# A change to a kernel

A Trainium2 kernel in raw Bass. Each change is traced through the code before it is run; then its result is given, and at the end why.

## The inputs

From the reference program:

~~~python
kernel_name = 'mk_adaln_d1_jaxref_r8_cd9d0f'
~~~

The reference program's inputs, by name, type and shape:

~~~text
L0_attn_x: float32 [1, 1024, 256]
L0_attn_W_to_kv: float32 [64, 256]
L0_attn_W_compress: float32 [32, 64]
L0_attn_ln_gamma: float32 [32]
L0_attn_ln_beta: float32 [32]
L0_attn_W_q_comp: float32 [32, 32]
L0_attn_W_kv_comp: float32 [64, 32]
L0_attn_W_comp2lat: float32 [64, 32]
L0_attn_W_out_res: float32 [256, 64]
L0_attn_b_out_res: float32 [256]
L0_ffn_gate_W_packed: int32 [2048, 128]
L0_ffn_gate_scales: float32 [2048, 8]
L0_ffn_up_W_packed: int32 [2048, 128]
L0_ffn_up_scales: float32 [2048, 8]
L0_ffn_down_W_packed: int32 [256, 1024]
L0_ffn_down_scales: float32 [256, 64]
L0_c: float32 [1, 256]
L0_wmod: float32 [256, 1536]
~~~

## The kernel

This version passes the check below. Parts that the changes do not touch are left out, as marked.

~~~python
from contextlib import ExitStack
import numpy as np
import concourse.bass as bass
from concourse import mybir
from concourse.alu_op_type import AluOpType as ALU
ACT = mybir.ActivationFunctionType
AX_X = mybir.AxisListType.X
F32 = mybir.dt.float32
F32R = mybir.dt.float32r
F16 = mybir.dt.float16
BF16 = mybir.dt.bfloat16
I32 = mybir.dt.int32
P = 128
T, D = 1024, 256
DLAT, DC = 64, 32
FF = 2048
TILES = T // P
HALF = 512
HT = HALF // P
KT = D // P
GROUPS = FF // (2 * P)
UNITS = 2 * GROUPS
WORDS = 3 * 2 * P
BLOCK = 32
REP = BLOCK // 2
EPS = 1e-5
SCALE = float(1.0 / np.sqrt(np.float32(DC)))
RSQRT_SEED = float(0x5F3759DF)
FP16_BIAS = 2.0 ** 14
C_ID, C_SELQ, C_SELK, C_MASK, C_MASKT, C_QM = 0, P, 2 * P, 3 * P, 4 * P, 5 * P
C_KM, C_OM, C_WM, C_N = C_QM + 1, C_QM + 2, C_QM + 3, C_QM + 4
A_KV, A_OUT, A_LAT, A_CMP, A_N = 0, D, 2 * D, 2 * D + 4 * DC, 2 * D + 5 * DC
QK = 3 * DC
OW = D + 2
B_QK, B_V, B_GAMMA, B_BETA, B_N = 0, 4 * DC, 5 * DC, 5 * DC + 1, 5 * DC + 2
SA, CA, GA, SB, CB, GB = range(6)
M_SA, M_CA, M_SB, M_CB, M_N = 0, 2, 4, 6, 8
RING = 3
N_LN1, N_LNC, N_LN2 = 0, 2, 4
DECODE_STEPS = 7
EARLY = 2
POOL_UNITS = 2 * (GROUPS - 1)
STEPS_AT_START = 11
H0_BLOCK = 4
H1_UNIT = 12
def build_block(nc, x, wmod, c_col, attn64, attn32, b_out, consts, rope, packed, scales, out):
    with ExitStack() as ctx:
        def sb(name, shape, dt=F32):
            return ctx.enter_context(nc.sbuf_tensor(name, shape, dt))
        def sem(name):
            return ctx.enter_context(nc.semaphore(name))
        ps = ctx.enter_context(nc.psum_tensor("ps", [P, 8, 512], F32))
        MODA_B, GA_B, WC_B, WO_B = 4, 5, 6, 7
        GATE, UP, Y = 0, 1, 2
# ... lines 55 to 68 left out
        mods = sb("mods", [P, M_N])
# ... lines 70 to 76 left out
        WOS = sb("WOS", [P, OW], F32R)
# ... lines 78 to 86 left out
        xn = sb("xn", [P, 2, HT, D])
        xnT = sb("xnT", [P, KT, HALF])
        hfull = xnT
# ... lines 90 to 94 left out
        QS = sb("QS", [P, 2, HALF], F32R)
        KS = sb("KS", [P, T], F32R)
        VS = sb("VS", [P, TILES, 2, P], F32R)
# ... lines 98 to 100 left out
        PF = sb("PF", [P, RING, HALF])
        PH = sb("PH", [P, RING, HALF], F32R)
        PL = sb("PL", [P, RING, HALF], F32R)
        o_hi = sb("o_hi", [P, HALF], F32R)
        OS = sb("OS", [P, HALF], F32R)
        H = sb("H", [P, 2, 2, 2, HALF], F32R)
        dec_a = sb("dec_a", [P, WORDS], I32)
        dec_b = sb("dec_b", [P, WORDS], I32)
        WS = sb("WS", [P, 2, 2, 2, 3, 2 * P], F32R)
# ... lines 110 to 113 left out
        IS = sb("IS", [P, 2, 2, HALF], F32R)
        ident = cst[:, C_ID:C_ID + P]
        x_in = [sem("x_in0"), sem("x_in1")]
        c_in, a64_in, a32_in, cst_in, bout_in, rope_in = sem("c_in"), sem("a64_in"), sem("a32_in"), sem("cst_in"), sem("bout_in"), sem("rope_in")
# ... lines 118 to 136 left out
        wcm_ready = sem("wcm_ready")
        wo_ready = sem("wo_ready")
        gab_ready = sem("gab_ready")
# ... lines 140 to 142 left out
        x1n_ready = sem("x1n_ready")
        x2n_ready = sem("x2n_ready")
        t1_done = sem("t1_done")
        t1_ready = sem("t1_ready")
        t2_done = sem("t2_done")
        c_done = sem("c_done")
# ... lines 149 to 160 left out
        s_done = sem("s_done")
        s_max = sem("s_max")
# ... lines 163 to 173 left out
        x1_ready = sem("x1_ready")
        h_full = sem("h_full")
        h_hi = sem("h_hi")
        h_lo = sem("h_lo")
# ... lines 178 to 186 left out
        def bank(b, n=512, p0=0, p1=P):
            return ps[p0:p1, b, 0:n]
        def wgroup(g):
            return wbuf[:, g].rearrange("p e (m n) -> p e m n", m=3)
        def pieces(h):
            return [(j, c0, min(c0 + 512, P * (HT * h + j + 1)))
                    for j in range(HT) for c0 in range(0, P * (HT * h + j + 1), 512)]
        def low_maker(k):
            pool = k >= HT and k % 2
            return p_lo[pool], len([j for j in range(k + 1) if (j >= HT and j % 2) == pool])
        def probs_low(engine, h, first, last):
            for b, k in blocks(h)[first:last]:
                c0 = first_col(h, b)
                engine.wait_ge(p_full, k + 1)
                engine.wait_ge(p_hi, k + 1)
                if k >= RING:
                    engine.wait_ge(pv_done, k - RING + 1)
                engine.tensor_tensor(PL[:, k % RING, c0:], PF[:, k % RING, c0:], PH[:, k % RING, c0:].bitcast(F32),
                                     ALU.subtract).then_inc(low_maker(k)[0], 1)
        def first_col(h, b):
            return max(0, P * (b - HT * h))
        def blocks(h):
            return [(b, b + HT * h) for b in range(HT * (h + 1))]
        def all_blocks(h):
            return sum(len(blocks(g)) for g in range(h + 1))
        def v_views(h):
            v_ps = bank(4 * h + 1, HT * DC).rearrange("p (j d) -> p j d", j=HT).unsqueeze(2).to_broadcast([P, HT, 3, DC])
            return v_ps, [VS[:, HT * h:HT * (h + 1), a, 0:QK].rearrange("p j (r d) -> p j r d", r=3) for a in range(2)]
        def inter_low(engine, n, b, later=True):
            engine.wait_ge(inter_done, n + 1)
            engine.wait_ge(i_hi, n + 1)
            if later:
                engine.wait_ge(down_done, n - 1)
            engine.tensor_tensor(IS[:, b, 1, :], inter[:, b, :], IS[:, b, 0, :].bitcast(F32),
                                 ALU.subtract).then_inc(i_lo, 1)
        def unit_banks(n):
            return (Y, Y + 1) if isinstance(n, int) and n == 1 else (GATE, UP)
        block = ctx.enter_context(nc.Block())
        @block.sync
        def _(sp):
            sp.dma_start(xres[:, 0:HT, :], x_d[:, 0:HT, :]).then_inc(x_in[0], 16)
            sp.dma_start(cst[:], consts).then_inc(cst_in, 16)
            sp.dma_start(wmod_sb[:, :, 0:2 * D], wmod_d[:, :, 0:2 * D]).then_inc(wmod_in[0], 16)
            sp.dma_start(xres[:, HT:, :], x_d[:, HT:, :]).then_inc(x_in[1], 16)
# ... lines 231 to 242 left out
        def _(act):
            act.dma_start(c_sb[:], c_col).then_inc(c_in, 16)
            act.dma_start(a64[:], attn64).then_inc(a64_in, 16)
            act.dma_start(a32[:], attn32).then_inc(a32_in, 16)
            act.dma_start(bout_sb[:], b_out.unsqueeze(0).to_broadcast([P, D])).then_inc(bout_in, 16)
            act.wait_ge(c_in, 16)
            act.activation(silu_t[:, 0, :], c_sb[:], ACT.Exp, scale=-1.0).then_inc(silu_exp, 1)
            def norm1_out(h):
                act.wait_ge(t1_done, h + 1)
                if h == 1:
                    act.wait_ge(c_done, 1)
                for k in range(KT):
                    act.activation(xnT[:, k, :], bank(4 * h + k), ACT.Copy).then_inc(t1_ready, 1)
            def qk_high(h):
                act.wait_ge(sel_done, h + 1)
                if h == 1:
                    act.wait_ge(qk_ready, 2)
                for j in range(2):
                    act.activation(qk_h[:, j, :], bank(4 * h + 2 + j), ACT.Copy).then_inc(qk_hi, 1)
            def v_high(h):
                act.wait_ge(qkv_done, h + 1)
                v_ps, (v_hi, _) = v_views(h)
                act.activation(v_hi, v_ps, ACT.Copy).then_inc(v_hi_ready, 1)
            def max_rows(h):
                act.wait_ge(m_done, h + 1)
                act.activation(QS[QK:P, h, :], bank(4 * h + 3, HALF, QK, P), ACT.Copy, scale=1.0 / DC).then_inc(m_ready, 1)
            def exps(h, first, last):
                for b, k in blocks(h)[first:last]:
                    c0 = first_col(h, b)
                    act.wait_ge(st_done, k + 1)
                    if k >= RING:
                        act.wait_ge(*low_maker(k - RING))
                        act.wait_ge(pv_done, k - RING + 1)
                    src = ps[:, 4 * h + b % 3, c0:HALF]
                    act.activation(PF[:, k % RING, c0:], src, ACT.Exp, scale=SCALE).then_inc(p_full, 1)
                    act.activation(PH[:, k % RING, c0:], src, ACT.Exp, scale=SCALE).then_inc(p_hi, 1)
            def out_high(h):
                act.wait_ge(pv_done, all_blocks(h))
                if h == 1:
                    act.wait_ge(o_ready, 1)
                act.activation(o_hi[:], bank(4 * h + 3), ACT.Copy).then_inc(o_hi_ready, 1)
            def stage_h(h, parts):
                act.wait_ge(t2_done, h + 1)
                act.wait_ge(modb_ready, 2)
                act.wait_ge(c_done, 2)
                if h == 1:
                    act.wait_ge(h_lo, 2)
                for e in parts:
                    act.activation(hfull[:, e, :], bank(4 * h + e), ACT.Identity, bias=mods[:, M_SB + e:M_SB + e + 1],
                                   scale=mods[:, M_CB + e:M_CB + e + 1]).then_inc(h_full, 1)
                for e in parts:
                    act.wait_ge(h_full, 2 * h + e + 1)
                    act.activation(H[:, h, 0, e, :], hfull[:, e, :], ACT.Copy).then_inc(h_hi, 1)
            def split_gu(G, g, static=True):
                if static and G < GROUPS:
                    act.wait_ge(dec_done, G + 1)
                if not static or G >= 2:
                    act.wait_ge(up_done, 2 * G - 2)
                par = G % 2 if static else g[1]
                src = wgroup(g if static else g[0])
                act.activation(WS[:, par, 0, :, 0:2, :], src[:, :, 0:2, :], ACT.Copy).then_inc(wgu_hi, 1)
            def split_d(G, g, static=True):
                if not static or G >= 2:
                    act.wait_ge(down_done, 2 * G - 2)
                par = G % 2 if static else g[1]
                src = wgroup(g if static else g[0])
                act.activation(WS[:, par, 0, :, 2, :], src[:, :, 2, :], ACT.Copy).then_inc(wd_hi, 1)
            def gelu(n, b, later=True):
                act.wait_ge(gate_done, n + 1)
                if later:
                    act.wait_ge(inter_done, n - 1)
                act.activation(gel[:, b, :], bank(unit_banks(n)[0]), ACT.Gelu_apprx_tanh).then_inc(gelu_done, 1)
            def inter_hi(n, b, later=True):
                act.wait_ge(inter_done, n + 1)
                if later:
                    act.wait_ge(down_done, n - 1)
                act.activation(IS[:, b, 0, :], inter[:, b, :], ACT.Copy).then_inc(i_hi, 1)
            norm1_out(0)
            v_high(0)
# ... lines 322 to 325 left out
            act.wait_ge(gb_done, 1)
            act.activation(gb_b[:], bank(WO_B, D), ACT.Copy).then_inc(gb_out, 1)
            out_high(0)
            v_high(1)
            split_gu(0, 0)
            split_d(0, 0)
            qk_high(1)
            max_rows(1)
            exps(1, 0, H0_BLOCK)
            stage_h(0, (0, 1))
            exps(1, H0_BLOCK, 2 * HT - 1)
            split_gu(1, 1)
            exps(1, 2 * HT - 1, 2 * HT)
            split_d(1, 1)
            for n in range(UNITS + 2):
                G = n // 2 + 1
                if n % 2 == 0 and G > 1:
                    split_gu(G, G % GROUPS)
                gelu(n, n % 2, n >= 2)
                if n == 0:
                    out_high(1)
                inter_hi(n, n % 2, n >= 2)
                if n % 2 and G > 1:
                    split_d(G, G % GROUPS)
                if n in (H1_UNIT, H1_UNIT + 1):
                    stage_h(1, (n - H1_UNIT,))
            with act.Fori(0, 3) as it:
                for j in range(4):
                    k = 2 + j // 2
                    if j % 2 == 0:
                        split_gu(2 * it + (GROUPS + k), (2 * it + k, k % 2), static=False)
                    n = 4 * it + (UNITS + 2 + j)
                    gelu(n, j % 2)
                    inter_hi(n, j % 2)
                    if j % 2:
                        split_d(2 * it + (GROUPS + k), (2 * it + k, k % 2), static=False)
            for n in range(2 * UNITS - 2, 2 * UNITS):
                gelu(n, n % 2)
                inter_hi(n, n % 2)
        @block.gpsimd
        def _(pool):
            pool.memset(idle[:], 0.0).then_inc(idle_ready, 1)
            for q, (dst, value) in enumerate(((power[:], -0.5), (KS[QK:P, :].bitcast(F32), 1.0),
# ... lines 369 to 371 left out
                if q:
                    pool.wait_ge(ones_ready, q)
                pool.memset(dst, value).then_inc(ones_ready, 1)
            pool.wait_ge(ones_ready, 6)
            def rsqrt(k):
                pool.wait_ge(var_ready[k], 1)
                pool.tensor_tensor(rstd[:, k, :], var[:, k, :], power[:], ALU.pow).then_inc(rstd_ready[k], 1)
            def add_bias(h):
                pool.wait_ge(gab_ready, 1)
                pool.wait_ge(x1n_ready, HT * (h + 1))
                for j in range(HT):
                    xt = xres[:, HT * h + j, :]
                    last = pool.tensor_tensor(xt, xt, gab[:], ALU.add)
                last.then_inc(xres_ready, 1)
            pool.wait_ge(a64_in, 16)
            pool.tensor_tensor(wsum[:], a64[:, A_KV:A_KV + D], a64[:, A_OUT:A_OUT + D], ALU.add).then_inc(wsum_ready, 1)
            rsqrt(N_LN1)
            pool.wait_ge(cst_in, 16)
            pool.tensor_copy(identb[:], ident).then_inc(bf_ready, 1)
            pool.tensor_copy(maskb[:].rearrange("p m n -> p (m n)"), cst[:, C_MASK:C_MASK + 2 * P]).then_inc(bf_ready, 1)
            rsqrt(N_LN1 + 1)
# ... lines 393 to 396 left out
            def low_gu(G, par, g):
                pool.wait_ge(wgu_hi, G + 1)
                pool.tensor_tensor(WS[:, par, 1, :, 0:2, :], wgroup(g)[:, :, 0:2, :],
                                   WS[:, par, 0, :, 0:2, :].bitcast(F32), ALU.subtract).then_inc(wgu_lo, 1)
            def low_d(G, par, g):
                pool.wait_ge(wd_hi, G + 1)
                pool.tensor_tensor(WS[:, par, 1, :, 2, :], wgroup(g)[:, :, 2, :],
                                   WS[:, par, 0, :, 2, :].bitcast(F32), ALU.subtract).then_inc(wd_lo, 1)
# ... lines 405 to 411 left out
            for n in range(POOL_UNITS):
                G = n // 2 + 1
# ... lines 414 to 425 left out
        def _(dve):
            steps = [0]
            def link(ins):
                steps[0] += 1
                ins.then_inc(chain, 1)
                dve.wait_ge(chain, steps[0])
            def layer_stats(h, k):
                tiles = range(HT * h, HT * (h + 1))
                for i in tiles:
                    dve.bn_stats(stats[:, i, :], xres[:, i, :]).then_inc(chain, 1)
                    steps[0] += 1
                dve.wait_ge(chain, steps[0])
                for i in tiles:
                    dve.bn_aggr(mv[:, i, :], stats[:, i, :]).then_inc(chain, 1)
                    steps[0] += 1
                dve.wait_ge(chain, steps[0])
                dve.tensor_scalar(var[:, k, :], mv[:, HT * h:HT * (h + 1), 1], EPS, None, ALU.add).then_inc(var_ready[k], 1)
            def stats1(h):
                dve.wait_ge(x_in[h], 16)
                layer_stats(h, N_LN1 + h)
            def norm1(h):
                dve.wait_ge(rstd_ready[N_LN1 + h], 1)
                for j in range(HT):
                    i = HT * h + j
                    dve.tensor_scalar(xn[:, h, j, :], xres[:, i, :], mv[:, i, 0:1], rstd[:, N_LN1 + h, j:j + 1],
                                      ALU.subtract, ALU.mult).then_inc(x1n_ready, 1)
            def stats2(h):
                dve.wait_ge(x1_ready, HT * (h + 1))
                layer_stats(h, N_LN2 + h)
            def norm2(h, tiles):
                dve.wait_ge(rstd_ready[N_LN2 + h], 1)
                for j in tiles:
                    i = HT * h + j
                    dve.tensor_scalar(xn[:, h, j, :].rearrange("p (e k) -> p e k", e=2),
                                      xres[:, i, :].rearrange("p (k e) -> p e k", e=2),
                                      mv[:, i, 0:1], rstd[:, N_LN2 + h, j:j + 1],
                                      ALU.subtract, ALU.mult).then_inc(x2n_ready, 1)
            def compress(h):
                dve.wait_ge(c_done, h + 1)
                link(dve.tensor_tensor(cc[:, h], bank(4 * h + 2, HT * DC).rearrange("p (j d) -> p j d", j=HT),
                                       cbias[:].unsqueeze(1).to_broadcast([P, HT, DC]), ALU.add))
                link(dve.tensor_tensor(csq[:, h], cc[:, h], cc[:, h], ALU.mult))
                link(dve.tensor_reduce(var[:, N_LNC + h, :], csq[:, h], AX_X, ALU.add))
                dve.tensor_scalar(var[:, N_LNC + h, :], var[:, N_LNC + h, :], 1.0 / DC, EPS,
                                  ALU.mult, ALU.add).then_inc(var_ready[N_LNC + h], 1)
            def normc(h):
                dve.wait_ge(rstd_ready[N_LNC + h], 1)
                dve.tensor_tensor(csq[:, h], cc[:, h], rstd[:, N_LNC + h, :].unsqueeze(2).to_broadcast([P, HT, DC]),
                                  ALU.mult).then_inc(chat_ready, 1)
            def gamma_beta(h):
                dve.wait_ge(cht_done, h + 1)
                dve.wait_ge(a32_in, 16)
                if h == 1:
                    dve.wait_ge(qkv_done, 1)
                dve.tensor_scalar(chT[:], bank(4 * h + 3, HALF, 0, DC), a32[:, B_GAMMA:B_GAMMA + 1],
                                  a32[:, B_BETA:B_BETA + 1], ALU.mult, ALU.add).then_inc(cht_ready, 1)
            def rotate(h):
                dve.wait_ge(qk_done, h + 1)
                dve.wait_ge(rope_in, 16)
                if h == 1:
                    dve.wait_ge(sel_done, 1)
                dve.tensor_tensor(prod[:], bank(4 * h), rope_sb[:, HALF * h:HALF * (h + 1)], ALU.mult).then_inc(prod_ready, 1)
            def split_v(h):
                v_ps, (v_hi, v_lo) = v_views(h)
                dve.wait_ge(v_hi_ready, h + 1)
                dve.tensor_tensor(v_lo, v_ps, v_hi.bitcast(F32), ALU.subtract).then_inc(v_ready, 1)
            def split_qk(h):
                dst = (QS[0:QK, h, :], KS[0:QK, HALF * h:HALF * (h + 1)])
                for j in range(2):
                    dve.wait_ge(qk_hi, 2 * h + j + 1)
                    dve.scalar_tensor_tensor(dst[j], qk_h[0:QK, j, :].bitcast(F32), cst[0:QK, C_QM + j:C_QM + j + 1],
                                             bank(4 * h + 2 + j, HALF, 0, QK), ALU.mult, ALU.add).then_inc(qk_ready, 1)
            def row_max(h, first, last):
                base = len(pieces(0)) * h
                for q in range(first, last):
                    j, c0, c1 = pieces(h)[q]
                    dst = nmax_p[:, j, c0 // 512:c0 // 512 + 1] if h else nmax[:, j:j + 1]
                    dve.wait_ge(s_done, base + q + 1)
                    dve.tensor_reduce(dst, bank(4 * h + q % 3, c1 - c0), AX_X, ALU.max, negate=True).then_inc(s_max, 1)
                if h and last == len(pieces(h)):
                    dve.wait_ge(s_max, base + last)
                    dve.tensor_reduce(nmax[:, HT:], nmax_p[:], AX_X, ALU.min).then_inc(nm_ready, 1)
            def out_stack(h):
                dve.wait_ge(o_hi_ready, h + 1)
                if h == 1:
                    dve.wait_ge(ao_done, HT)
                dve.scalar_tensor_tensor(OS[:], o_hi[:].bitcast(F32), cst[:, C_OM:C_OM + 1], bank(4 * h + 3),
                                         ALU.mult, ALU.add).then_inc(o_ready, 1)
            def residual1(h, tiles):
                dve.wait_ge(xres_ready, h + 1)
                for j in tiles:
                    i = HT * h + j
                    dve.wait_ge(ao_done, i + 1)
                    link(dve.reciprocal(rden[:, i:i + 1], ps[:, 4 * h + j, D:D + 1]))
                    dve.scalar_tensor_tensor(xres[:, i, :], ps[:, 4 * h + j, 0:D], rden[:, i:i + 1], xres[:, i, :],
                                             ALU.mult, ALU.add).then_inc(x1_ready, 1)
            def h_low(h, parts):
                for e in parts:
                    dve.wait_ge(h_hi, 2 * h + e + 1)
                    dve.tensor_tensor(H[:, h, 1, e, :], hfull[:, e, :], H[:, h, 0, e, :].bitcast(F32),
                                      ALU.subtract).then_inc(h_lo, 1)
            def decode(g, first=0, last=DECODE_STEPS):
                bits = wbuf[:, g, 0, :].bitcast(I32)
                vals = dec_a[:].bitcast(F16).rearrange("p (n e) -> p n e", e=2)
                if first == 0:
                    dve.wait_ge(grp_in[g], 32)
                    if g:
                        dve.wait_ge(dec_done, g)
                for s in range(first, last):
                    if s:
                        dve.wait_ge(chain, steps[0])
                    steps[0] += s < DECODE_STEPS - 1
                    if s == 0:
                        dve.tensor_scalar(dec_a[:], bits, 0xFF, None, ALU.bitwise_and).then_inc(chain, 1)
                    elif s == 1:
                        dve.tensor_scalar(dec_b[:], dec_a[:], 4097.0, None, ALU.mult).then_inc(chain, 1)
                    elif s == 2:
                        dve.tensor_scalar(dec_a[:], dec_b[:], 0x70007, 9, ALU.bitwise_and,
                                          ALU.logical_shift_left).then_inc(chain, 1)
                    elif s == 3:
                        dve.tensor_scalar(dec_b[:], dec_b[:], 0x80008, 12, ALU.bitwise_and,
                                          ALU.logical_shift_left).then_inc(chain, 1)
                    elif s == 4:
                        dve.tensor_tensor(dec_a[:], dec_a[:], dec_b[:], ALU.bitwise_or).then_inc(chain, 1)
                    elif s == 5:
                        dve.scalar_tensor_tensor(wbuf[:, g, 0, :], vals[:, :, 0], FP16_BIAS, wbuf[:, g, 1, :],
                                                 ALU.mult, ALU.mult).then_inc(chain, 1)
                    else:
                        dve.scalar_tensor_tensor(wbuf[:, g, 1, :], vals[:, :, 1], FP16_BIAS, wbuf[:, g, 1, :],
                                                 ALU.mult, ALU.mult).then_inc(dec_done, 1)
            def decode_more(first, last):
                for s in range(first, min(last, DECODE_STEPS * (GROUPS - EARLY))):
                    decode(EARLY + s // DECODE_STEPS, s % DECODE_STEPS, s % DECODE_STEPS + 1)
            def steps_before(n):
                return STEPS_AT_START + n if n <= 3 else STEPS_AT_START + 3 + 7 * (n - 3) // 2
            def inter_full(n, b, later=True):
                dve.wait_ge(up_done, n + 1)
                dve.wait_ge(gelu_done, n + 1)
                if later:
                    dve.wait_ge(i_hi, n - 1)
                    dve.wait_ge(i_lo, n - 1)
                dve.tensor_tensor(inter[:, b, :], bank(unit_banks(n)[1]), gel[:, b, :], ALU.mult).then_inc(inter_done, 1)
            def scale_out(h):
                for j in range(HT):
                    if j < 2:
                        dve.wait_ge(half_done, h + 1)
                    else:
                        dve.wait_ge(down_done, UNITS * (h + 1))
                    src = ps[:, Y + j // 2, D * (j % 2):D * (j % 2 + 1)]
                    dve.tensor_tensor(ys[:, j, :], src, gb_b[:], ALU.mult).then_inc(ys_ready, 1)
                    if h == 1 and j:
                        residual2(h, j - 1)
            def residual2(h, j):
                xt = xres[:, HT * h + j, :]
                dve.wait_ge(ys_ready, HT * h + j + 1)
                dve.tensor_tensor(xt, ys[:, j, :], xt, ALU.add).then_inc(y_ready, 1)
            stats1(0)
            dve.wait_ge(silu_exp, 1)
            link(dve.tensor_scalar(silu_t[:, 1, :], silu_t[:, 0, :], 1.0, None, ALU.add))
            link(dve.reciprocal(silu_t[:, 2, :], silu_t[:, 1, :]))
            dve.tensor_tensor(silu[:], c_sb[:], silu_t[:, 2, :], ALU.mult).then_inc(silu_ready, 1)
            norm1(0)
            dve.wait_ge(wc_done, 1)
            wc_ps = bank(WC_B, KT * DC).rearrange("p (k d) -> p k d", k=KT)
            link(dve.tensor_reduce(wc_mean[:], wc_ps, AX_X, ALU.add))
            link(dve.tensor_scalar(wc_mean[:], wc_mean[:], 1.0 / DC, None, ALU.mult))
            link(dve.tensor_tensor(wcc[:], wc_ps, wc_mean[:].unsqueeze(2).to_broadcast([P, KT, DC]), ALU.subtract))
            stats1(1)
            dve.wait_ge(moda_done, 1)
            dve.tensor_copy(mods[:, M_SA:M_SA + KT], bank(MODA_B)[:, M_SA:M_SA + KT]).then_inc(sa_ready, 1)
            link(dve.tensor_scalar(mods[:, M_CA:M_CA + KT], bank(MODA_B)[:, M_CA:M_CA + KT], 1.0, None, ALU.add))
            for k in range(KT):
                dve.tensor_scalar(wcm[:, k, :], wcc[:, k, :], mods[:, M_CA + k:M_CA + k + 1], None,
                                  ALU.mult).then_inc(wcm_ready, 1)
            def gate_floor(dst, src, tmp):
                link(dve.tensor_scalar(tmp[:, 0, :], src, 0.0, 2.0, ALU.is_ge, ALU.mult))
                link(dve.tensor_scalar(tmp[:, 0, :], tmp[:, 0, :], -1.0, None, ALU.add))
                link(dve.tensor_tensor(tmp[:, 1, :], src, tmp[:, 0, :], ALU.mult))
                link(dve.scalar_tensor_tensor(dst, tmp[:, 1, :], 0.25, tmp[:, 0, :], ALU.max, ALU.mult))
            dve.wait_ge(bias_done, 1)
            link(dve.tensor_copy(cbias[:], bank(WC_B)[:, 64:64 + DC]))
            norm1(1)
            compress(0)
            decode(0, 0, 2)
            normc(0)
            decode(0, 2, 4)
            gamma_beta(0)
            decode(0, 4, 5)
            rotate(0)
            dve.wait_ge(ga_done, 1)
            gate_floor(ga_b[:], bank(GA_B, D), ga_t)
            dve.wait_ge(bout_in, 16)
            dve.tensor_tensor(gab[:], ga_b[:], bout_sb[:], ALU.mult).then_inc(gab_ready, 1)
            split_v(0)
            split_qk(0)
            dve.wait_ge(wo_done, 1)
            link(dve.tensor_tensor(wo[:], bank(WO_B, D), ga_b[:], ALU.mult))
            link(dve.tensor_copy(wo_hi[:], wo[:]))
            dve.scalar_tensor_tensor(WOS[:, 0:D], wo_hi[:].bitcast(F32), cst[:, C_WM:C_WM + 1], wo[:],
                                     ALU.mult, ALU.add).then_inc(wo_ready, 1)
            row_max(0, 0, HT)
            dve.wait_ge(modb_done, 1)
            modb = bank(WC_B)[:, D:D + M_N]
            dve.tensor_copy(mods[:, M_SB:M_SB + KT], modb[:, M_SB:M_SB + KT]).then_inc(modb_ready, 1)
            dve.tensor_scalar(mods[:, M_CB:M_CB + KT], modb[:, M_CB:M_CB + KT], 1.0, None, ALU.add).then_inc(modb_ready, 1)
            decode(0, 5)
            compress(1)
# ... lines 633 to 643 left out
            residual1(0, range(HT - 1))
            split_qk(1)
            residual1(0, (HT - 1,))
            row_max(1, 0, len(pieces(1)))
            stats2(0)
            probs_low(dve, 1, 0, 1)
            norm2(0, range(HT))
            probs_low(dve, 1, 2, 3)
            decode(1, 6)
            decode_more(0, 3)
            h_low(0, (0, 1))
            decode_more(3, 5)
            probs_low(dve, 1, 4, 5)
            decode_more(5, 7)
            probs_low(dve, 1, 6, 7)
            decode_more(7, STEPS_AT_START)
            for n in range(UNITS + 2):
                inter_full(n, n % 2, n >= 2)
                if n == 0:
                    out_stack(1)
                elif n >= POOL_UNITS:
# ... lines 665 to 693 left out
        def _(pe):
            def mm(o, lhsT, rhs, start=True, stop=True):
                return pe.matmul(o, lhsT, rhs, start=start, stop=stop)
            def products(o, pairs):
                for k, (a, b) in enumerate(pairs):
                    last = mm(o, a, b, k == 0, k == len(pairs) - 1)
                return last
            def mod_columns(o, vec, paired):
                for k in range(KT):
                    base = vec * D + (k if paired else k * P)
                    step = 2 if paired else 1
                    for kt in range(KT):
                        last = mm(o[:, k:k + 1], wmod_sb[:, kt, base:base + step * (P - 1) + 1:step],
                                  silu[:, kt:kt + 1], kt == 0, kt == KT - 1)
                return last
            def stay_warm(b, count):
                for _ in range(count):
                    mm(bank(b), idle[:, 0:P], idle[:])
            pe.wait_ge(idle_ready, 1)
            stay_warm(WC_B, 14)
            pe.wait_ge(a64_in, 16)
            for k in range(KT):
                last = mm(bank(WC_B)[:, DC * k:DC * (k + 1)], a64[:, A_KV + P * k:A_KV + P * (k + 1)],
                          a64[:, A_CMP:A_CMP + DC])
            last.then_inc(wc_done, 1)
            pe.wait_ge(wsum_ready, 1)
            mm(bank(WO_B, D), a64[:, A_LAT:A_LAT + 4 * DC], wsum[:]).then_inc(wo_done, 1)
            stay_warm(MODA_B, 5)
            pe.wait_ge(silu_ready, 1)
            pe.wait_ge(wmod_in[0], 16)
            mod_columns(bank(MODA_B)[:, M_SA:M_SA + KT], SA, False)
            mod_columns(bank(MODA_B)[:, M_CA:M_CA + KT], CA, False).then_inc(moda_done, 1)
            def transpose1(h):
                pe.wait_ge(cst_in, 16)
                if h == 1:
                    pe.wait_ge(wcm_ready, KT)
                    pe.wait_ge(gab_ready, 1)
                for j in range(HT):
                    pe.wait_ge(x1n_ready, HT * h + j + 1)
                    for k in range(KT):
                        last = pe.transpose(ps[:, 4 * h + k, P * j:P * (j + 1)], xn[:, h, j, P * k:P * (k + 1)], ident)
                last.then_inc(t1_done, 1)
            def project_c(h):
                if h == 1:
                    pe.wait_ge(modb_ready, 2)
                pe.wait_ge(wcm_ready, KT)
                pe.wait_ge(t1_ready, KT * (h + 1))
                for j in range(HT):
                    last = products(ps[:, 4 * h + 2, DC * j:DC * (j + 1)],
                                    [(xnT[:, k, P * j:P * (j + 1)], wcm[:, k, :]) for k in range(KT)])
                last.then_inc(c_done, 1)
            def transpose_c(h):
                pe.wait_ge(chat_ready, h + 1)
                if h == 1:
                    pe.wait_ge(wo_ready, 1)
                for j in range(HT):
                    last = pe.transpose(ps[0:DC, 4 * h + 3, P * j:P * (j + 1)], csq[:, h, j, :], ident)
                last.then_inc(cht_done, 1)
            def project_qkv(h):
                pe.wait_ge(cht_ready, h + 1)
                pe.wait_ge(a32_in, 16)
                mm(bank(4 * h), a32[:, B_QK:B_QK + 4 * DC], chT[:]).then_inc(qk_done, 1)
                for j in range(HT):
                    last = mm(ps[:, 4 * h + 1, DC * j:DC * (j + 1)], chT[:, P * j:P * (j + 1)], a32[:, B_V:B_V + DC])
                last.then_inc(qkv_done, 1)
            def stack_qk(h):
                pe.wait_ge(prod_ready, h + 1)
                mm(bank(4 * h + 2), cst[:, C_SELQ:C_SELQ + P], prod[:])
                mm(bank(4 * h + 3), cst[:, C_SELK:C_SELK + P], prod[:]).then_inc(sel_done, 1)
            def scores(h, first, last):
                pe.wait_ge(qk_ready, 2 * (h + 1))
                pe.wait_ge(bf_ready, 2)
                pe.wait_ge(v_ready, h + 1)
                base = len(pieces(0)) * h
                for q in range(first, last):
                    j, c0, c1 = pieces(h)[q]
                    if q >= 3:
                        pe.wait_ge(s_max, base + q - 2)
                    i = HT * h + j
                    o = bank(4 * h + q % 3, c1 - c0)
                    diag = c1 == P * (i + 1)
                    last = mm(o, QS[0:QK, h, P * j:P * (j + 1)], KS[0:QK, c0:c1], True, not diag)
                    if diag:
                        last = mm(o[:, c1 - c0 - P:], identb[:], maskb[:, 0, :], False, True)
                    last.then_inc(s_done, 1)
            def max_rows(h):
                if h == 0:
                    pe.wait_ge(s_max, len(pieces(0)))
                else:
                    pe.wait_ge(nm_ready, 1)
                for j in range(HT):
                    i = HT * h + j
                    last = mm(ps[QK:P, 4 * h + 3, P * j:P * (j + 1)], nmax[:, i:i + 1].to_broadcast([P, DC]), ident)
                last.then_inc(m_done, 1)
            def key_scores(h, b, k):
                c0 = first_col(h, b)
                pe.wait_ge(m_ready, h + 1)
                pe.wait_ge(ones_ready, 6)
                if b >= 3:
                    pe.wait_ge(p_full, k - 2)
                    pe.wait_ge(p_hi, k - 2)
                diag = b >= HT * h
                last = mm(ps[:, 4 * h + b % 3, c0:HALF], KS[:, P * b:P * (b + 1)], QS[:, h, c0:], True, not diag)
                if diag:
                    last = mm(ps[:, 4 * h + b % 3, c0:c0 + P], identb[:], maskb[:, 1, :], False, True)
                last.then_inc(st_done, 1)
            def attend(h, b, k):
                c0 = first_col(h, b)
                pe.wait_ge(p_hi, k + 1)
                pe.wait_ge(*low_maker(k))
                end = len(blocks(h)) - 1
                for q, (v, p) in enumerate(((0, PH), (0, PL), (1, PH))):
                    last = mm(ps[:, 4 * h + 3, c0:HALF], VS[:, b, v, :], p[:, k % RING, c0:], b == 0 and q == 0, b == end and q == 2)
                last.then_inc(pv_done, 1)
            def output(h):
                pe.wait_ge(o_ready, h + 1)
                pe.wait_ge(wo_ready, 1)
                for j in range(HT):
                    mm(ps[:, 4 * h + j, 0:OW], OS[:, P * j:P * (j + 1)], WOS[:]).then_inc(ao_done, 1)
            def transpose2(h):
                for j in range(HT):
                    pe.wait_ge(x2n_ready, HT * h + j + 1)
                    for k in range(KT):
                        last = pe.transpose(ps[:, 4 * h + k, P * j:P * (j + 1)], xn[:, h, j, P * k:P * (k + 1)], ident)
                last.then_inc(t2_done, 1)
            def gate_up(n, G, h, par, e, first=False, later=True, after_own_banks=False):
                banks = unit_banks(n)
                if first:
                    pe.wait_ge(h_hi, 2 * (h + 1))
                    pe.wait_ge(h_lo, 2 * (h + 1))
                if e == 0:
                    pe.wait_ge(wgu_hi, G + 1)
                    pe.wait_ge(wgu_lo, G + 1)
                for m, (dst, done) in enumerate(zip(banks, (gate_done, up_done))):
                    if later:
                        pe.wait_ge((gelu_done, inter_done)[m], 1 if after_own_banks else n)
                    products(bank(dst), [(WS[:, par, a, k, m, P * e:P * (e + 1)], H[:, h, b, k, :])
                                         for a, b in ((0, 0), (0, 1), (1, 0)) for k in range(2)]).then_inc(done, 1)
            def down(n, G, h, par, e, first=False, last=False, any_h=None):
                pe.wait_ge(i_hi, n + 1)
                if e == 0:
                    pe.wait_ge(wd_hi, G + 1)
                    pe.wait_ge(wd_lo, G + 1)
                if first and h == 0:
                    pe.wait_ge(gelu_done, 2)
                    pe.wait_ge(inter_done, 2)
                elif first:
                    pe.wait_ge(ys_ready, HT)
                for m in range(2):
                    for q, (a, b) in enumerate(((0, 0), (1, 0), (0, 1))):
                        if b and m == 0:
                            pe.wait_ge(i_lo, n + 1)
                        for j in range(2):
                            ins = mm(ps[:, Y + m, D * j:D * (j + 1)], IS[:, e, b, P * (2 * m + j):P * (2 * m + j + 1)],
                                     WS[:, par, a, e, 2, :], first and q == j == 0, last and q == 2 and j == 1)
                    if last and m == 0:
                        ins.then_inc(half_done, 1)
                ins.then_inc(down_done, 1)
            transpose1(0)
            stay_warm(2, 4)
            pe.wait_ge(sa_ready, 1)
            products(bank(WC_B)[:, 64:64 + DC], [(mods[:, M_SA + k:M_SA + k + 1].to_broadcast([P, P]), wcc[:, k, :])
                                               for k in range(KT)]).then_inc(bias_done, 1)
            project_c(0)
            pe.wait_ge(wmod_in[1], 16)
            products(bank(GA_B, D), [(silu[:, k:k + 1].to_broadcast([P, P]), wmod_sb[:, k, GA * D:(GA + 1) * D])
                                   for k in range(KT)]).then_inc(ga_done, 1)
            stay_warm(3, 4)
            transpose_c(0)
            stay_warm(0, 3)
            project_qkv(0)
            stack_qk(0)
            transpose1(1)
            stay_warm(0, 2)
            scores(0, 0, HT)
            for m, vec in ((M_SB, SB), (M_CB, CB)):
# ... lines 870 to 882 left out
                                     for k in range(KT)]).then_inc(gb_done, 1)
            attend(0, 2, 2)
            attend(0, 3, 3)
            project_qkv(1)
            output(0)
            pe.wait_ge(gb_out, 1)
            stack_qk(1)
            stay_warm(4, 10)
            scores(1, 0, len(pieces(1)))
            stay_warm(7, 3)
            max_rows(1)
            stay_warm(4, 4)
            for b, k in blocks(1):
                key_scores(1, b, k)
                if b == 2 * HT - 2:
                    gate_up(0, 0, 0, 0, 0, first=True, later=False)
                if b >= 2:
                    attend(1, b - 2, k - 2)
                if b == H0_BLOCK - 1:
                    transpose2(0)
            gate_up(1, 0, 0, 0, 1, later=False)
            attend(1, b - 1, k - 1)
            attend(1, b, k)
            for n in range(1, UNITS + 3):
                if n > 1:
                    gate_up(n, n // 2, n // UNITS, n // 2 % 2, n % 2, first=n == UNITS, after_own_banks=n == 2)
                if n == 1:
                    output(1)
                elif n == H1_UNIT:
                    transpose2(1)
                d = n - 2
                if d >= 0:
                    down(d, d // 2, d // UNITS, d // 2 % 2, d % 2, first=d % UNITS == 0, last=d == UNITS - 1)
            with pe.Fori(0, 3) as it:
                for j in range(4):
                    u, d = 3 + j, 1 + j
                    gate_up(4 * it + (UNITS + u), 2 * it + (GROUPS + u // 2), 1, u // 2 % 2, u % 2)
                    down(4 * it + (UNITS + d), 2 * it + (GROUPS + d // 2), 1, d // 2 % 2, d % 2)
            n = 2 * UNITS - 1
            gate_up(n, n // 2, 1, n // 2 % 2, 1)
            for d in (n - 2, n - 1, n):
                down(d, d // 2, 1, d // 2 % 2, d % 2, last=d == n)
def kernel(**inputs):
    import concourse.bacc as bacc
# ... lines 927 to 955 left out
    def by_group(w):
        k = w.shape[1]
        return w.reshape(GROUPS, P, 2, k).transpose(0, 3, 2, 1).reshape(GROUPS, k, 2 * P)
    def down_by_group(w):
        return w.T.reshape(GROUPS, -1, D)
# ... lines 961 to 974 left out
    args = [nc.dram_tensor(k, v.shape, mybir.dt.from_np(v.dtype), kind="ExternalInput").ap() for k, v in ins.items()]
    out = nc.dram_tensor("out", (1, T, D), F32, kind="ExternalOutput").ap()
# ... lines 977 to 979 left out
~~~

## The check

Each version is built for the chip and then run in the instruction-level simulator with its race detector on. The run must end, and the outputs must be finite and agree with the reference within bounds. A version can fail by a data race, a semaphore race, a deadlock, NaN or inf, wrong values, a read of memory that it has not written, or a refusal by the build. The simulator fills memory that was never written with NaN and refuses most reads of bytes that still belong to an earlier tile.

## Change 1, to the kernel above

~~~diff
--- before.py
+++ after.py
@@ -251,7 +251,7 @@
                 act.wait_ge(t1_done, h + 1)
                 if h == 1:
                     act.wait_ge(c_done, 1)
-                for k in range(KT):
+                for k in range(KT) if h else (0,):
                     act.activation(xnT[:, k, :], bank(4 * h + k), ACT.Copy).then_inc(t1_ready, 1)
             def qk_high(h):
                 act.wait_ge(sel_done, h + 1)
@@ -281,18 +281,21 @@
                 if h == 1:
                     act.wait_ge(o_ready, 1)
                 act.activation(o_hi[:], bank(4 * h + 3), ACT.Copy).then_inc(o_hi_ready, 1)
-            def stage_h(h, parts):
-                act.wait_ge(t2_done, h + 1)
+            def stage_h0():
+                act.wait_ge(t2_done, 1)
                 act.wait_ge(modb_ready, 2)
-                act.wait_ge(c_done, 2)
-                if h == 1:
-                    act.wait_ge(h_lo, 2)
-                for e in parts:
-                    act.activation(hfull[:, e, :], bank(4 * h + e), ACT.Identity, bias=mods[:, M_SB + e:M_SB + e + 1],
-                                   scale=mods[:, M_CB + e:M_CB + e + 1]).then_inc(h_full, 1)
-                for e in parts:
-                    act.wait_ge(h_full, 2 * h + e + 1)
-                    act.activation(H[:, h, 0, e, :], hfull[:, e, :], ACT.Copy).then_inc(h_hi, 1)
+                for e in range(2):
+                    if e == 1:
+                        act.wait_ge(h_full, 1)
+                    act.activation(H[:, 0, 0, e, :], bank(e), ACT.Identity, bias=mods[:, M_SB + e:M_SB + e + 1],
+                                   scale=mods[:, M_CB + e:M_CB + e + 1]).then_inc(h_hi, 1)
+            def stage_h1(e):
+                act.wait_ge(t2_done, 2)
+                act.wait_ge(h_lo, 2)
+                act.activation(hfull[:, e, :], bank(4 + e), ACT.Identity, bias=mods[:, M_SB + e:M_SB + e + 1],
+                               scale=mods[:, M_CB + e:M_CB + e + 1]).then_inc(h_full, 1)
+                act.wait_ge(h_full, 2 + e + 1)
+                act.activation(H[:, 1, 0, e, :], hfull[:, e, :], ACT.Copy).then_inc(h_hi, 1)
             def split_gu(G, g, static=True):
                 if static and G < GROUPS:
                     act.wait_ge(dec_done, G + 1)
@@ -332,7 +335,7 @@
             qk_high(1)
             max_rows(1)
             exps(1, 0, H0_BLOCK)
-            stage_h(0, (0, 1))
+            stage_h0()
             exps(1, H0_BLOCK, 2 * HT - 1)
             split_gu(1, 1)
             exps(1, 2 * HT - 1, 2 * HT)
@@ -348,7 +351,7 @@
                 if n % 2 and G > 1:
                     split_d(G, G % GROUPS)
                 if n in (H1_UNIT, H1_UNIT + 1):
-                    stage_h(1, (n - H1_UNIT,))
+                    stage_h1(n - H1_UNIT)
             with act.Fori(0, 3) as it:
                 for j in range(4):
                     k = 2 + j // 2
@@ -501,7 +504,7 @@
                     j, c0, c1 = pieces(h)[q]
                     dst = nmax_p[:, j, c0 // 512:c0 // 512 + 1] if h else nmax[:, j:j + 1]
                     dve.wait_ge(s_done, base + q + 1)
-                    dve.tensor_reduce(dst, bank(4 * h + q % 3, c1 - c0), AX_X, ALU.max, negate=True).then_inc(s_max, 1)
+                    dve.tensor_reduce(dst, bank(4 * h + q % 4, c1 - c0), AX_X, ALU.max, negate=True).then_inc(s_max, 1)
                 if h and last == len(pieces(h)):
                     dve.wait_ge(s_max, base + last)
                     dve.tensor_reduce(nmax[:, HT:], nmax_p[:], AX_X, ALU.min).then_inc(nm_ready, 1)
@@ -519,6 +522,15 @@
                     link(dve.reciprocal(rden[:, i:i + 1], ps[:, 4 * h + j, D:D + 1]))
                     dve.scalar_tensor_tensor(xres[:, i, :], ps[:, 4 * h + j, 0:D], rden[:, i:i + 1], xres[:, i, :],
                                              ALU.mult, ALU.add).then_inc(x1_ready, 1)
+            def full_h0():
+                dve.wait_ge(t2_done, 1)
+                dve.wait_ge(c_done, 2)
+                for e in (1, 0):
+                    if e == 0:
+                        dve.wait_ge(h_hi, 1)
+                    dve.tensor_scalar(hfull[:, e, :], bank(e), mods[:, M_CB + e:M_CB + e + 1],
+                                      mods[:, M_SB + e:M_SB + e + 1], ALU.mult, ALU.add).then_inc(h_full, 1)
+                dve.wait_ge(h_full, 2)
             def h_low(h, parts):
                 for e in parts:
                     dve.wait_ge(h_hi, 2 * h + e + 1)
@@ -590,7 +602,8 @@
             link(dve.tensor_reduce(wc_mean[:], wc_ps, AX_X, ALU.add))
             link(dve.tensor_scalar(wc_mean[:], wc_mean[:], 1.0 / DC, None, ALU.mult))
             link(dve.tensor_tensor(wcc[:], wc_ps, wc_mean[:].unsqueeze(2).to_broadcast([P, KT, DC]), ALU.subtract))
-            stats1(1)
+            dve.wait_ge(t1_done, 1)
+            dve.tensor_copy(xnT[:, 1, :], bank(1)).then_inc(t1_ready, 1)
             dve.wait_ge(moda_done, 1)
             dve.tensor_copy(mods[:, M_SA:M_SA + KT], bank(MODA_B)[:, M_SA:M_SA + KT]).then_inc(sa_ready, 1)
             link(dve.tensor_scalar(mods[:, M_CA:M_CA + KT], bank(MODA_B)[:, M_CA:M_CA + KT], 1.0, None, ALU.add))
@@ -602,10 +615,11 @@
                 link(dve.tensor_scalar(tmp[:, 0, :], tmp[:, 0, :], -1.0, None, ALU.add))
                 link(dve.tensor_tensor(tmp[:, 1, :], src, tmp[:, 0, :], ALU.mult))
                 link(dve.scalar_tensor_tensor(dst, tmp[:, 1, :], 0.25, tmp[:, 0, :], ALU.max, ALU.mult))
+            stats1(1)
             dve.wait_ge(bias_done, 1)
             link(dve.tensor_copy(cbias[:], bank(WC_B)[:, 64:64 + DC]))
+            compress(0)
             norm1(1)
-            compress(0)
             decode(0, 0, 2)
             normc(0)
             decode(0, 2, 4)
@@ -650,9 +664,9 @@
             norm2(0, range(HT))
             probs_low(dve, 1, 2, 3)
             decode(1, 6)
-            decode_more(0, 3)
+            full_h0()
             h_low(0, (0, 1))
-            decode_more(3, 5)
+            decode_more(0, 5)
             probs_low(dve, 1, 4, 5)
             decode_more(5, 7)
             probs_low(dve, 1, 6, 7)
@@ -706,6 +720,16 @@
                         last = mm(o[:, k:k + 1], wmod_sb[:, kt, base:base + step * (P - 1) + 1:step],
                                   silu[:, kt:kt + 1], kt == 0, kt == KT - 1)
                 return last
+            def transpose1(h):
+                pe.wait_ge(cst_in, 16)
+                if h == 1:
+                    pe.wait_ge(wcm_ready, KT)
+                    pe.wait_ge(gab_ready, 1)
+                for j in range(HT):
+                    pe.wait_ge(x1n_ready, HT * h + j + 1)
+                    for k in range(KT):
+                        last = pe.transpose(ps[:, 4 * h + k, P * j:P * (j + 1)], xn[:, h, j, P * k:P * (k + 1)], ident)
+                last.then_inc(t1_done, 1)
             def stay_warm(b, count):
                 for _ in range(count):
                     mm(bank(b), idle[:, 0:P], idle[:])
@@ -718,21 +742,12 @@
             last.then_inc(wc_done, 1)
             pe.wait_ge(wsum_ready, 1)
             mm(bank(WO_B, D), a64[:, A_LAT:A_LAT + 4 * DC], wsum[:]).then_inc(wo_done, 1)
-            stay_warm(MODA_B, 5)
+            stay_warm(0, 3)
+            transpose1(0)
             pe.wait_ge(silu_ready, 1)
             pe.wait_ge(wmod_in[0], 16)
             mod_columns(bank(MODA_B)[:, M_SA:M_SA + KT], SA, False)
             mod_columns(bank(MODA_B)[:, M_CA:M_CA + KT], CA, False).then_inc(moda_done, 1)
-            def transpose1(h):
-                pe.wait_ge(cst_in, 16)
-                if h == 1:
-                    pe.wait_ge(wcm_ready, KT)
-                    pe.wait_ge(gab_ready, 1)
-                for j in range(HT):
-                    pe.wait_ge(x1n_ready, HT * h + j + 1)
-                    for k in range(KT):
-                        last = pe.transpose(ps[:, 4 * h + k, P * j:P * (j + 1)], xn[:, h, j, P * k:P * (k + 1)], ident)
-                last.then_inc(t1_done, 1)
             def project_c(h):
                 if h == 1:
                     pe.wait_ge(modb_ready, 2)
@@ -767,10 +782,10 @@
                 base = len(pieces(0)) * h
                 for q in range(first, last):
                     j, c0, c1 = pieces(h)[q]
-                    if q >= 3:
-                        pe.wait_ge(s_max, base + q - 2)
+                    if q >= 4:
+                        pe.wait_ge(s_max, base + q - 3)
                     i = HT * h + j
-                    o = bank(4 * h + q % 3, c1 - c0)
+                    o = bank(4 * h + q % 4, c1 - c0)
                     diag = c1 == P * (i + 1)
                     last = mm(o, QS[0:QK, h, P * j:P * (j + 1)], KS[0:QK, c0:c1], True, not diag)
                     if diag:
@@ -849,8 +864,6 @@
                     if last and m == 0:
                         ins.then_inc(half_done, 1)
                 ins.then_inc(down_done, 1)
-            transpose1(0)
-            stay_warm(2, 4)
             pe.wait_ge(sa_ready, 1)
             products(bank(WC_B)[:, 64:64 + DC], [(mods[:, M_SA + k:M_SA + k + 1].to_broadcast([P, P]), wcc[:, k, :])
                                                for k in range(KT)]).then_inc(bias_done, 1)
@@ -903,16 +916,14 @@
             gate_up(1, 0, 0, 0, 1, later=False)
             attend(1, b - 1, k - 1)
             attend(1, b, k)
-            for n in range(1, UNITS + 3):
-                if n > 1:
-                    gate_up(n, n // 2, n // UNITS, n // 2 % 2, n % 2, first=n == UNITS, after_own_banks=n == 2)
-                if n == 1:
+            for n in range(2, UNITS + 3):
+                gate_up(n, n // 2, n // UNITS, n // 2 % 2, n % 2, first=n == UNITS, after_own_banks=n == 2)
+                if n == 2:
                     output(1)
                 elif n == H1_UNIT:
                     transpose2(1)
                 d = n - 2
-                if d >= 0:
-                    down(d, d // 2, d // UNITS, d // 2 % 2, d % 2, first=d % UNITS == 0, last=d == UNITS - 1)
+                down(d, d // 2, d // UNITS, d // 2 % 2, d % 2, first=d % UNITS == 0, last=d == UNITS - 1)
             with pe.Fori(0, 3) as it:
                 for j in range(4):
                     u, d = 3 + j, 1 + j
~~~

### Trace

1. The diff, hunk by hunk.
 - `norm1_out`: for h=0 ACT copies only k=0 (bank 0 to `xnT[:,0]`), one `t1_ready`.
 - `stage_h` splits into `stage_h0` (banks 0 and 1 straight to H high, `h_hi`, waits `h_full`) and `stage_h1` (banks 4 and 5 through `hfull`), with two call sites.
 - `row_max`: bank `4h + q%3` becomes `4h + q%4`.
 - `full_h0`: new DVE writes of `hfull` from banks 1 and 0, `h_full`.
 - DVE order: a copy of bank 1 to `xnT[:,1]` where `stats1(1)` was; `stats1(1)` later; `compress(0)` before `norm1(1)`; `full_h0()` before `h_low`; decode steps regrouped.
 - PE: `transpose1` defined and called earlier, `stay_warm(0, 3)` for `stay_warm(MODA_B, 5)`, `stay_warm(2, 4)` dropped.
 - PE `scores`: period 4 in banks, wait `s_max >= base + q - 3` for q >= 4.
 - PE unit loop starts at 2, with `output(1)` after `gate_up(2)`.

2. `t1_ready`. Can `project_c(0)` start early now that two engines increment? It waits for `KT * (h + 1)` = 2; ACT gives one, DVE gives one. ACT's h=1 increments stand behind `c_done >= 1`, which follows `project_c(0)`. So 2 can only mean both halves, and `project_c(1)` waits for 4. ACT reads bank 0 and DVE reads bank 1, different banks. The next PE write of either is after `t1_ready >= 2`. Closed.

3. The earlier `transpose1(0)`. Does it form a cycle? It needs `cst_in` and `x1n_ready` 1 to 4, from `norm1(0)`, which on DVE needs `silu_exp` and `rstd_ready`, nothing later of PE. DVE then waits `wc_done`, issued earlier on PE, and `t1_done`, which PE reaches without `sa_ready`. `silu_ready` comes before `norm1(0)`. No cycle. `stay_warm(0, 3)` writes bank 0 ahead of the transposes on the same engine, whose MATMULs complete in program order per the Trainium skill's TensorE page.

4. `stats1(1)` and `compress(0)`. `cbias` is written under `link`, so `compress(0)` reads it finished. `compress(0)` waits `c_done` 1; `project_c(0)` needs `wcm_ready` 2 and `t1_ready` 2, both issued before on DVE. `norm1(1)` waits `rstd_ready[1]`; Pool runs `rsqrt(N_LN1 + 1)` after the mask copies, fed by `stats1(1)`, which stands earlier. Pool lines 393 to 396 are left out; nothing printed conflicts.

5. The h=0 staging handshake. ACT e=0 reads bank 0, giving `h_hi` 1; DVE e=1 reads bank 1, giving `h_full` 1. ACT e=1 waits `h_full >= 1`, then reads bank 1; DVE e=0 waits `h_hi >= 1`, then reads bank 0. Never the same bank at once, and no cycle since each first step waits only for `t2_done` (DVE also `c_done` 2). `hfull` aliases `xnT`: its readers in `project_c(1)` are finished at `c_done` 2. Does DVE read its own `mods[:, M_CB]` safely? `project_c(1)` waits `modb_ready` 2 before `c_done` 2, so the write is ordered. `dve.wait_ge(h_full, 2)` precedes `h_low`, whose low part is `hfull - H high`, so the pair sums to `hfull` however the two engines round. `gate_up(0)` overwrites banks 0 and 1 only after `h_hi` 2 and `h_lo` 2.

6. `stage_h1` lost `modb_ready` and `c_done`. ACT waited `modb_ready` in `stage_h0`, and `h_lo >= 2` follows DVE's `c_done` 2. Its `h_full` waits are 3 and 4, after DVE's two and ACT's own. These hold.

7. `t2_done` reachability. PE issues `transpose2(0)` at b=3, after `attend(1, 1)`; ACT has then done `exps(1, 0, 4)`, whose b=3 exp needs `pv_done` 5 from `attend(1, 0)` at b=2. DVE's `probs_low(dve, 1, 2, 3)` needs `pv_done` 4, already met. `norm2` stands before `full_h0`. No block from the printed lines.

8. `scores(0, 0, HT)`. `pieces(0)` has four pieces, so q = 0..3 use banks 0, 1, 2, 3 and no `s_max` wait fires. Does bank 3 still hold K from `stack_qk(0)`? `qk_ready >= 2` means `split_qk(0)` read banks 2 and 3, after ACT's `qk_hi`. `max_rows(0)` writes bank 3 on partitions 96 to 127 after `s_max` 4. That closes half 0.

9. `scores(1, 0, len(pieces(1)))`. Rows of 640, 768, 896 and 1024 columns give two pieces each, so 8. Banks run q=0:4, 1:5, 2:6, 3:7, 4:4, 5:5, 6:6, 7:7. With `base` = 4, q=4 waits `s_max >= 5` (q=0 reduced) and q=7 waits `s_max >= 8` (q=3 reduced). At the entry `qk_ready >= 4` frees banks 6 and 7, and `gb_out` was waited before `stack_qk(1)`. Within the function the reuse is right.

10. What follows on PE? The unchanged lines are `scores(1, 0, len(pieces(1)))`, `stay_warm(7, 3)`, `max_rows(1)`. `stay_warm(7, 3)` runs `mm(bank(b), idle[:, 0:P], idle[:])` three times into bank 7, with start=True and no wait. With period 3 the scores used banks 4 to 6 only, so bank 7 was free. Now q=7 lands in bank 7, 512 columns on all partitions. Is DVE's read of q=7 finished first? DVE does `dve.wait_ge(s_done, base + q + 1)` = 12, then `dve.tensor_reduce(dst, bank(4 * h + q % 4, ...))` on bank 7, then `s_max` 12. PE raises `s_done` to 12 with the last matmul of q=7 and goes straight to the warm matmuls. The first PE wait afterwards is `pe.wait_ge(nm_ready, 1)` in `max_rows(1)`, behind the three writes. Nothing orders the overwrite after the read.

11. Consequence. The warm matmul overwrites bank 7 while DVE reads it or before. The Trainium skill's PSUM page says a TensorE write and a VectorE read of one bank and quadrant at once is a collision, which the hardware does not arbitrate. The idle operand is zeros, so the maximum could also be damaged, but the unordered pair itself comes first. DVE cannot start before `s_done` 12, and PE has nothing to wait for, so the overlap does not depend on a lucky schedule.

12. Remaining place: `output(1)` at n=2. `gate_up(2)` waits `gelu_done` and `inter_done` 1 only; ACT's `out_high(1)` and DVE's `out_stack(1)` follow unit 0 and need `pv_done`, already issued. `down(0)` waits `gelu_done` 2 and `inter_done` 2, from `gate_up(1)` issued earlier. No cycle.

13. Weighing: the handshakes, the copy split and the reordering close. The one fault is the PE write of `stay_warm(7, 3)` against DVE's reduction of piece q=7 in bank 7, unordered on every schedule. The expected failure is a data race on PSUM bank 7.

Verdict before the run: it fails with a data race (chance of passing: 3 in 100).

### Result

The version failed with a data race.

~~~text
PsumBankConflict: PSUM bank conflict (core 0): DVE READ(ps) and the earlier PE WRITE(ps) both use PSUM bank 7, partitions 0-31, and nothing orders them: the earlier instruction is PE instruction #166 and engine DVE is only synchronized with PE instructions through #163.
Prior Instruction I-1477 :  PE Matmult out=[dt.float32@ps_set+3584:[[4096, 128], [1, 512]]] in=[dt.bfloat16@idle_set:[[512, 128], [1, 512]], dt.bfloat16@idle_set:[[512, 128], [1, 128]]] start_tensor_calc=True stop_tensor_calc=True tile_size=(128, 128) tile_position=(0, 0) 
Current Instruction I-845 : DVE TensorReduce wait:S[s_done]>=12 out=[dt.float32@nmax_p_set+7:[[8, 128], [1, 1]]] in=[dt.float32@ps_set+3584:[[4096, 128], [1, 512]]] op=AluOpType.max axis=AxisListType.X negate=True  update:S[s_max]++1
Prior Instruction Traceback:
  File 
~~~

## Trying a fix

Steps 10 and 11 found this fault: I-1477 (PE #166) is a zero matmul of `stay_warm(7, 3)`, I-845 the waiting piece q=7 reduction (`s_done` 12) of bank 7. The warm matmuls need a bank already reduced, and bank 4 is freed first.

~~~diff
--- before.py
+++ after.py
@@ -903,5 +903,6 @@
             stay_warm(4, 10)
             scores(1, 0, len(pieces(1)))
-            stay_warm(7, 3)
+            pe.wait_ge(s_max, len(pieces(0)) + 5)
+            stay_warm(4, 3)
             max_rows(1)
             stay_warm(4, 4)
~~~

The wait is for `s_max` 9: four pieces of half 0 and q=0 to 4 of half 1. Piece q=4 is the last in bank 4, so its reduction precedes the zeros, and `key_scores` later restarts that bank. DVE reaches 9 without later PE work, so no cycle arises. The remaining risk is a second fault, hidden so far, in the staging or the moved `output(1)`. Chance of passing: 86 in 100.

The patched version passed the check.

The pass confirms that giving the warm matmuls a bank whose scores are already reduced cures the fault in the simulator; the patched version was not run on a chip. The wait is needed, because without it bank 4 may still hold piece q=4 unreduced. It puts these three matmuls after the reduction of q=4; the scores of q=7 had already waited for those of q=0 to q=3. Placing them after `nm_ready`, beside `stay_warm(4, 4)`, would also order them, but this was not run.

## Why change 1 failed

The deciding rule comes from the check's message: accesses by two engines to one bank and partitions are refused when nothing orders them, whatever values they carry. Before the change, `q % 3` kept the half-1 scores out of the warm-up bank, so those matmuls needed no wait.

A run on a chip could go wrong too: the Trainium skill's PSUM page says such a collision raises an error and gives wrong reads, and the zero product could replace scores still to be reduced (not run).

The trace in hindsight. Step 10 decided it. Step 7 is false in "ACT has then done `exps(1, 0, 4)`": `attend(1, 1)` waits `p_hi` 6, so PE's position guarantees b=0 and b=1, while b=2 and b=3 may be pending. Step 12 is false in "waits `gelu_done` and `inter_done` 1 only": with e == 0 and G = 1, `gate_up(2)` also waits `wgu_hi` and `wgu_lo` 2. Step 4 is false in "both issued before on DVE": one of the two `t1_ready` increments comes from ACT's `norm1_out(0)`. Step 5 is false in "each first step waits only for `t2_done`": ACT's also waits `modb_ready` 2. Step 11 goes too far in "the overlap does not depend on a lucky schedule": the missing order holds on every schedule, while whether the two accesses overlap depends on timing, and the step itself allows that the write comes before the read. None of these touches the verdict. Step 4 rested partly on left-out Pool lines. The patched version keeps the handshakes, `stage_h0` and the `output(1)` placement unchanged, so its pass settles those doubts for the simulator.

To carry over. When a change widens a PSUM bank rotation, list every other access to the newly used bank, warm-up matmuls included, and check that each is ordered, directly or through other waits, against the accesses that the rotation now makes to that bank from other engines.
